# A change to a kernel

A Trainium2 kernel in raw Bass. Each change is traced through the code before it is run; then its result is given, and at the end why.

## The inputs

From the reference program:

~~~python
kernel_name = 'mk_lm_tower_d1_tok_ids1024_r4_c6f0f7'
~~~

The reference program's inputs, by name, type and shape:

~~~text
x: int32 [16, 128]
mask_BS_i2_0: int32 [16, 128]
L0_tok_W_word: float32 [30522, 256]
L0_tok_W_pos: float32 [128, 256]
L0_tok_W_seg: float32 [3, 256]
L0_tok_gamma: float32 [256]
L0_tok_beta: float32 [256]
L0_attn_Wq: float32 [256, 256]
L0_attn_Wkv: float32 [128, 256]
L0_attn_Wproj: float32 [256, 256]
L0_ffn_W_gate: float32 [256, 8]
L0_ffn_b_gate: float32 [8]
L0_ffn_W1: float32 [8, 256, 256]
L0_ffn_b1: float32 [8, 256]
L0_ffn_W2: float32 [8, 256, 256]
L0_ffn_b2: float32 [8, 256]
~~~

## The kernel

This version passes the check below. Parts that the changes do not touch are left out, as marked.

~~~python
from contextlib import ExitStack
import numpy as np
import concourse.bass as bass
from concourse import mybir
ALU = mybir.AluOpType
ACT = mybir.ActivationFunctionType
F32 = mybir.dt.float32
F32R = mybir.dt.float32r
BF16 = mybir.dt.bfloat16
I32 = mybir.dt.int32
U32 = mybir.dt.uint32
AX_X = mybir.AxisListType.X
P = 128
SEQS = 16
PAIRS = SEQS // 2
D = 256
KC = D // P
HEADS, KVH, HD = 16, 4, 16
REP = HEADS // KVH
QK = (HEADS + KVH) * HD
QKV = QK + KVH * HD
EXPERTS, TOPK = 8, 2
TOKENS = SEQS * P
CAP = TOKENS + P
SLOTS = TOKENS * TOPK // P + EXPERTS - 1
SPARE = EXPERTS - 1
ROW = D + 2
NO_TOKEN = float(1 << 20)
LN_EPS, NORM_EPS, TOK_EPS = 1e-5, 1e-6, 1e-6
MASKED = -1e30
SEGS, FIRST = 3, 3
HP = 32
LN_STEPS, NORM_STEPS, ROPE_STEPS, STAGE_STEPS = 14, 4, 3, 3
ROUTE_STEPS, CHOSEN_STEPS, TABLE_STEPS = 9, 2, 12
XBUF, YBUF, TBUF, CBUF, RBUF = 4, 4, 8, 8, 2
POS = [(2 * FIRST, 8), (8, 12), (12, SEQS)]
AHEAD = 3
C_ID, C_COS, C_SIN = 0, 128, 144
C_ECAP, C_EID = 160, 168
C_SLOT = 176
C_THR = C_SLOT + SLOTS
C_TRI = C_THR + SEQS
C_TOK = C_TRI + EXPERTS * EXPERTS
C_CS = C_TOK + SEQS
C_ROW = C_CS + P
C_WIDTH = C_ROW + 1
B_ID, B_BEFORE, B_ONES, B_MASK = 0, 128, 256, 384
B_WIDTH = 384 + REP * P
class SlotValues:
    def __init__(self, nc, table, engine, max_val):
        self.nc, self.table, self.engine, self.max_val, self.values = nc, table, engine, max_val, {}
    def fetch(self, a, b):
        if a < SLOTS:
            _, values = self.nc.values_load_multi_w_load_instructions(
                self.table[0:1, a:b], engines=[self.engine], min_val=0, max_val=self.max_val,
                skip_runtime_bounds_check_because="the table is worked out within the bounds")
            self.values = dict(zip(range(a, b), values)) | {k: v for k, v in self.values.items() if k > a - 6}
    def __call__(self, s):
        return self.values[s]
def attention_moe_program(nc, x_idx, seg_idx, w_word, w_pos, w_seg, gamma, beta, w_qkv, w_proj,
                          w_gate, b_gate, w1, b1, w2, b2, seg_rows, consts, consts_bf, out):
    x_rows = nc.dram_tensor("x_rows", (EXPERTS * CAP + SPARE * P, ROW), F32).ap()
    y_rows = nc.dram_tensor("y_rows", (TOPK * TOKENS, D), F32).ap()
    with ExitStack() as ctx:
        def sb(name, shape, dt=F32):
            return ctx.enter_context(nc.sbuf_tensor(name, shape, dt))
        def sem(name):
            return ctx.enter_context(nc.semaphore(name))
        def sems(name, count):
            return [sem(f"{name}{n}") for n in range(count)]
        cf = sb("cf", [P, C_WIDTH])
        cb = sb("cb", [P, B_WIDTH], BF16)
        ident = cf[:, C_ID:C_ID + P]
        gam = sb("gam", [P, D])
        bet = sb("bet", [P, D])
        bg = sb("bg", [P, EXPERTS])
        widx = sb("widx", [P, SEQS], I32)
        sidx = sb("sidx", [P, SEQS], I32)
        h = sb("h", [P, SEQS, D])
        rows = sb("rows", [P, 2 * RBUF, ROW])
        biases = sb("biases", [P, 2, EXPERTS * D])
        wq = sb("wq", [P, KC, QKV])
        wp = sb("wp", [P, KC, D])
        wg = sb("wg", [P, KC, EXPERTS])
        w1_hi = sb("w1_hi", [P, KC, EXPERTS * D], F32R)
        w1_lo = sb("w1_lo", [P, KC, EXPERTS * D], F32R)
        w2_hi = sb("w2_hi", [P, KC, EXPERTS * D], F32R)
        w2_lo = sb("w2_lo", [P, KC, EXPERTS * D], F32R)
        half = sb("half", [P, 2])
        tiny = sb("tiny", [P, 1])
        bn = sb("bn", [P, 2, 6])
        mv = sb("mv", [P, 2, 2])
        var_e = sb("var_e", [P, 2])
        rstd = sb("rstd", [P, 2])
        rstd2 = sb("rstd2", [P, 2])
        nmr2 = sb("nmr2", [P, 2])
        xn = sb("xn", [P, 2, 2, D])
        xT = sb("xT", [P, KC, 2, P])
        sq = sb("sq", [P, 2, QK])
        ss = sb("ss", [P, 2 * (HEADS + KVH)])
        lnss = sb("lnss", [P, 2 * (HEADS + KVH)])
        nrm = sb("nrm", [P, 2 * (HEADS + KVH)])
        inv = sb("inv", [P, 2 * (HEADS + KVH)])
        rn = sb("rn", [P, 2, 2 * (HEADS + KVH)])
        kcos = sb("kcos", [P, 2, KVH, HD])
        ksin = sb("ksin", [P, 2, KVH, HD])
        qst = sb("qst", [P, 2, 2, HEADS * HP])
        kst = sb("kst", [P, 2, 2, KVH * HP])
        vz = sb("vz", [P, 2, 2, KVH * HP])
        kT = sb("kT", [P, 2, P])
        qT = sb("qT", [P, 2, REP * P])
        prob = sb("prob", [P, 2, KVH, REP * P])
        yd = sb("yd", [P, 2, REP * P])
        rden = sb("rden", [P, 2 * HEADS])
        y = sb("y", [P, 2, D])
        yT = sb("yT", [P, KC, 2, P])
        x2T = sb("x2T", [P, KC, 2, P])
        xT_hi = sb("xT_hi", [P, KC, 2, P], F32R)
        xT_lo = sb("xT_lo", [P, KC, 2, P], F32R)
        yT_hi = sb("yT_hi", [P, KC, 2, P], F32R)
        yT_lo = sb("yT_lo", [P, KC, 2, P], F32R)
        sco = sb("sco", [P, 2, EXPERTS])
        top = sb("top", [P, SEQS, 8])
        topi = sb("topi", [P, 2, 8], U32)
        topf = sb("topf", [P, 2, TOPK])
        pick = sb("pick", [P, 2, TOPK, EXPERTS])
        chosen = sb("chosen", [P, 2, EXPERTS], BF16)
        seen = sb("seen", [P, 2, EXPERTS], BF16)
        place = sb("place", [P, 2, EXPERTS])
        picked = sb("picked", [P, 2, TOPK, EXPERTS])
        destf = sb("destf", [P, 2, TOPK])
        dest = sb("dest", [P, SEQS, TOPK], I32)
        pad_rows = sb("pad_rows", [P, ROW])
        bn3 = sb("bn3", [P, 2, 6])
        mv3 = sb("mv3", [P, 2, 2])
        rstd3 = sb("rstd3", [P, 2])
        nmr3 = sb("nmr3", [P, 2])
        var3 = sb("var3", [P, 2])
        cnt = sb("cnt", [P, EXPERTS])
        over = sb("over", [P, EXPERTS, SEQS])
        tiles = sb("tiles", [P, EXPERTS])
        before_e = sb("before_e", [P, EXPERTS, EXPERTS])
        ends = sb("ends", [P, EXPERTS])
        slot_e = sb("slot_e", [P, SLOTS])
        slot_0 = sb("slot_0", [P, SLOTS])
        slot_r = sb("slot_r", [P, SLOTS])
        slot_row = sb("slot_row", [P, SLOTS], I32)
        slot_col = sb("slot_col", [P, SLOTS], I32)
        pad_row = sb("pad_row", [P, EXPERTS], I32)
        second = sb("second", [P, TBUF])
        to_row = sb("to_row", [P, TBUF], I32)
        ps = ctx.enter_context(nc.psum_tensor("ps", [P, 8, 512], F32))
        table_in, masks_in, gate_in, norms_in = sem("table_in"), sem("masks_in"), sem("gate_in"), sem("norms_in")
        wq_in, wp_in, tiny_ready = sem("wq_in"), sem("wp_in"), sem("tiny_ready")
        word_ids_in, seg_ids_in, seg_rows_in = sem("word_ids_in"), sem("seg_ids_in"), sem("seg_rows_in")
        pos_rows_in = sem("pos_rows_in")
        seg_picked, seg_product, segments_summed = sem("seg_picked"), sem("seg_product"), sem("segments_summed")
        w1_in, w2_in, biases_in = sem("w1_in"), sem("w2_in"), sem("biases_in")
        positions_in = sems("positions_in", len(POS))
        words_added, segments_added = sems("words_added", SEQS), sems("segments_added", SEQS)
        half_ready, vz_ready, filled = sem("half_ready"), sem("vz_ready"), sem("filled")
        expert_weights_high, expert_weights_cut = sem("expert_weights_high"), sem("expert_weights_cut")
        embedding_steps, rstd_ready, rstd2_ready = sem("embedding_steps"), sem("rstd_ready"), sem("rstd2_ready")
        nmr2_ready, xn_ready = sem("nmr2_ready"), sem("xn_ready")
        x_transposed, x_copied = sem("x_transposed"), sem("x_copied")
        qkv_ready, squares_ready, values_ready = sem("qkv_ready"), sem("squares_ready"), sem("values_ready")
        squares_summed, near_norms, norm_steps = sem("squares_summed"), sem("near_norms"), sem("norm_steps")
        rotation_steps, k_staged, q_staged = sem("rotation_steps"), sem("k_staged"), sem("q_staged")
        k_transposed, k_copied = sem("k_transposed"), sem("k_copied")
        q_transposed, q_rotated = sems("q_transposed", 2), sems("q_rotated", 2)
        scores_ready, probs_ready = sems("scores_ready", 2), sems("probs_ready", 2)
        outputs_ready, outputs_copied = sems("outputs_ready", 2), sems("outputs_copied", 2)
        outputs_transposed, outputs_normalised = sems("outputs_transposed", 2), sem("outputs_normalised")
        y_transposed, y_copied = sem("y_transposed"), sem("y_copied")
        projected, residual_added = sem("projected"), sem("residual_added")
        x2_steps, x2_rstd_ready, nmr3_ready = sem("x2_steps"), sem("x2_rstd_ready"), sem("nmr3_ready")
        x2_ready = sem("x2_ready")
        x2_transposed, x2_copied = sem("x2_transposed"), sem("x2_copied")
        gate_ready, route_steps, seen_ready = sem("gate_ready"), sem("route_steps"), sem("seen_ready")
        chosen_ready, before_ready, places_ready = sem("chosen_ready"), sem("before_ready"), sem("places_ready")
        places_picked, dest_ready = sem("places_picked"), sem("dest_ready")
        rows_sent = sems("rows_sent", RBUF)
        totals_ready, totals_copied = sem("totals_ready"), sem("totals_copied")
        pad_row_ready, padding_written, table_steps = sem("pad_row_ready"), sem("padding_written"), sem("table_steps")
        slot_in, slot_transposed = sems("slot_in", XBUF), sem("slot_transposed")
        slot_high_ready, slot_low_ready = sem("slot_high_ready"), sem("slot_low_ready")
        up_ready, hidden_ready, hidden_transposed = sem("up_ready"), sem("hidden_ready"), sem("hidden_transposed")
        hidden_high_ready, hidden_low_ready = sem("hidden_high_ready"), sem("hidden_low_ready")
        down_ready, slot_out_ready = sem("down_ready"), sem("slot_out_ready")
        second_ready, to_row_ready = sem("second_ready"), sem("to_row_ready")
        slot_sent = sems("slot_sent", YBUF)
        outputs_in, mixed, out_written = sems("outputs_in", CBUF), sem("mixed"), sem("out_written")
        def bc(ap, n, axis):
            ap = ap.unsqueeze(axis)
            shape = list(ap.shape)
            shape[axis] = n
            return ap.broadcast_to(shape)
        def part(t, *shape):
            flat = t.rearrange("p a c -> p (a c)") if len(t.shape) == 3 else t.rearrange("p b a c -> p (b a c)")
            return flat[:, 0:shape[0] * shape[1]].rearrange("p (m n) -> p m n", m=shape[0])
        sq_f = sq.rearrange("p a n -> p (a n)")
        past = sq_f[:, 0:SLOTS * EXPERTS].rearrange("p (s e) -> p s e", e=EXPERTS)
        past_n = sq_f[:, SLOTS * EXPERTS:2 * SLOTS * EXPERTS].rearrange("p (s e) -> p s e", e=EXPERTS)
        slot_x, slot_y, hid = part(qst.rearrange("p b a n -> p (b a) n"), XBUF, ROW), part(yd, YBUF, D), y
        prob_f = prob.rearrange("p a g n -> p (a g n)")
        b1_f, b2_f = biases[:, 0, :], biases[:, 1, :]
        coming = prob_f.rearrange("p (c k d) -> p c k d", c=CBUF, k=TOPK)
        early = 2 * FIRST * P
        seg_ids, seg_one_hot = prob_f[0:SEGS, 0:early].bitcast(I32), prob_f[0:SEGS, early:2 * early]
        seg_table, pos_rows = y[0:SEGS, 0, :], h[:, SEQS - 1, :]
        def bank(n):
            return ps[:, n, :]
        S_BANK, QKV_BANK, SEG_BANK = 0, 4, (2, 3, 6)
        X_BANK, Q_BANK, K_BANK, V_BANK = 4, (3, 7), 0, (7, 1)
        HEADS_BANK, Y_BANK, PROJ_BANK = 6, 7, 6
        X2_BANK, GATE_BANK, PLACE_BANK = 2, 5, 6
        qk_ps = ps[:, QKV_BANK:QKV_BANK + 2, 0:QK]
        v_ps = ps[:, QKV_BANK:QKV_BANK + 2, QK:QKV].rearrange("p a (g d) -> p a g d", d=HD)
        y_ps = ps[:, HEADS_BANK:HEADS_BANK + 2, :].rearrange("p a (s c) -> p a s c", c=HP)
        vz_v = vz.rearrange("p b a (g c) -> p b a g c", c=HP)
        q_rows = qst.rearrange("p b a (s c) -> p b a s c", c=HP)
        k_rows = kst.rearrange("p b a (g c) -> p (b a g) c", c=HP)
        w1_f = [w1_hi.rearrange("p k n -> p (k n)"), w1_lo.rearrange("p k n -> p (k n)")]
        w2_f = [w2_hi.rearrange("p k n -> p (k n)"), w2_lo.rearrange("p k n -> p (k n)")]
        PIECES = PAIRS // 2
        PIECE = KC * EXPERTS * D // PIECES
        def live(p):
            return 0 <= p < PAIRS
        def write_padding(eng, first, end):
            eng.wait_ge(pad_row_ready, 1)
            _, ends = nc.values_load_multi_w_load_instructions(
                pad_row[0:1, first:end], engines=[eng.engine], min_val=0, max_val=EXPERTS * CAP - P,
                skip_runtime_bounds_check_because="an expert has between none and all of the tokens")
            for at in ends:
                eng.dma_start(x_rows[bass.ds(at, P), :], pad_rows[:]).then_inc(padding_written, 16)
        block = ctx.enter_context(nc.Block())
        @block.sync
        def _(sp):
            sp.dma_start(widx[:], x_idx).then_inc(word_ids_in, 16)
            def positions(n):
                a, b = POS[n]
                sp.dma_start(h[:, a:b, :], bc(w_pos, b - a, 1)).then_inc(positions_in[n], 16)
            sp.dma_start(seg_ids, seg_rows.partition_broadcast(SEGS)).then_inc(seg_rows_in, 16)
            sp.dma_start(seg_table, w_seg).then_inc(seg_rows_in, 16)
            sp.dma_start(pos_rows, w_pos).then_inc(pos_rows_in, 16)
            sp.dma_start(sidx[:], seg_idx).then_inc(seg_ids_in, 16)
            sp.dma_start(gam[:], gamma.partition_broadcast(P)).then_inc(norms_in, 16)
            sp.dma_start(bet[:], beta.partition_broadcast(P)).then_inc(norms_in, 16)
            for t in range(2 * FIRST - 2):
                sp.wait_ge(words_added[t], 16)
            for n in range(len(POS)):
                if POS[n][1] == SEQS:
                    sp.wait_ge(seg_product, FIRST)
                positions(n)
            sp.wait_ge(segments_added[7], 16)
            for dst, src, done in ((w1_lo, w1, w1_in), (w2_lo, w2, w2_in)):
                for k in range(KC):
                    sp.dma_start(dst[:, k, :].bitcast(F32).rearrange("p (e d) -> p e d", e=EXPERTS),
                                 src.rearrange("e (k p) d -> k p e d", p=P)[k]).then_inc(done, 16)
            sp.dma_start(b1_f, b1.rearrange("e d -> (e d)").partition_broadcast(P)).then_inc(biases_in, 16)
            sp.dma_start(b2_f, b2.rearrange("e d -> (e d)").partition_broadcast(P)).then_inc(biases_in, 16)
            sp.wait_ge(filled, 4)
            sp.dma_start(x_rows[EXPERTS * CAP:, :].rearrange("(n p) c -> p n c", p=P),
                         bc(pad_rows[:], SPARE, 1)).then_inc(padding_written, 16)
            write_padding(sp, 0, 4)
            sp.wait_ge(table_steps, TABLE_STEPS)
            def slot_at(s):
                return sp.value_load(slot_row[0:1, bass.ds(s, 1)], min_val=0, max_val=EXPERTS * CAP + (SPARE - 1) * P)
            def load_slot(row, n):
                sp.dma_start(slot_x[:, n, :], x_rows[bass.ds(row, P), :]).then_inc(slot_in[n], 16)
            def next_slot(s, n):
                row = slot_at(s)
                sp.wait_ge(slot_transposed, s - XBUF + 1)
                sp.wait_ge(to_row_ready, s - XBUF + 1)
                load_slot(row, n)
            first_rows = [slot_at(s) for s in range(XBUF)]
            sp.wait_ge(padding_written, 16 * (EXPERTS + 1))
            for n in range(RBUF):
                sp.wait_ge(rows_sent[n], 16 * 2 * TOPK * (PAIRS // RBUF))
            for s in range(XBUF):
                load_slot(first_rows[s], s)
            whole = SLOTS - SLOTS % XBUF
            with sp.Fori(XBUF, whole, XBUF) as s:
                for n in range(XBUF):
                    next_slot(s + n, n)
            for s in range(whole, SLOTS):
                next_slot(s, s % XBUF)
            for n in range(YBUF):
                sp.wait_ge(slot_sent[n], 16 * len(range(n, SLOTS, YBUF)))
            back = y_rows.rearrange("(k t p) d -> t p k d", k=TOPK, p=P)
            for t in range(SEQS):
                n = t % CBUF
                if t >= CBUF:
                    sp.wait_ge(mixed, 2 * (t - CBUF + 2 - t % 2))
                sp.dma_start(coming[:, n], back[t]).then_inc(outputs_in[n], 16)
        @block.gpsimd
        def _(pool):
            def gather(t, table, idx, done, op=ALU.add):
                nc.gpsimd.indirect_dma_start(
                    out=h[:, t, :], out_offset=None, in_=table,
                    in_offset=bass.IndirectOffsetOnAxis(ap=idx[:, t:t + 1], axis=0),
                    compute_op=op).then_inc(done, 16)
            def early_words(t):
                pool.wait_ge(word_ids_in, 16)
                gather(t, w_word, widx, words_added[t], ALU.bypass)
            def words(p):
                pool.wait_ge(word_ids_in, 16)
                for t in (2 * p, 2 * p + 1):
                    pool.wait_ge(positions_in[max(n for n, (a, b) in enumerate(POS) if a <= t)], 16)
                    gather(t, w_word, widx, words_added[t])
            def segments(p):
                pool.wait_ge(seg_ids_in, 16)
                for t in (2 * p, 2 * p + 1):
                    pool.wait_ge(words_added[t], 16)
                    gather(t, w_seg, sidx, segments_added[t])
            def power(out_ap, in_ap, done):
                pool.wait_ge(half_ready, 1)
                nc.gpsimd.tensor_tensor(out_ap, in_ap, half[:, 0:2], ALU.pow).then_inc(done, 1)
            def embedding_power(p):
                pool.wait_ge(embedding_steps, LN_STEPS * p + 5)
                power(rstd[:], var_e[:], rstd_ready)
            def attention_power(p):
                pool.wait_ge(embedding_steps, LN_STEPS * p + 14)
                if p >= 1:
                    pool.wait_ge(xn_ready, 2 * p)
                power(rstd2[:], var_e[:], rstd2_ready)
            def expert_power(p):
                pool.wait_ge(x2_steps, 5 * (p + 1))
                if p >= 1:
                    pool.wait_ge(x2_ready, 2 * p)
                power(rstd3[:], var3[:], x2_rstd_ready)
            def scatter(p):
                pool.wait_ge(dest_ready, p + 1)
                pool.wait_ge(x2_ready, 2 * (p + 1))
                for t in (2 * p, 2 * p + 1):
                    for k in range(TOPK):
                        nc.gpsimd.indirect_dma_start(
                            out=x_rows, out_offset=bass.IndirectOffsetOnAxis(ap=dest[:, t, k:k + 1], axis=0),
                            in_=rows[:, t % (2 * RBUF), :], in_offset=None).then_inc(rows_sent[p % RBUF], 16)
# ... lines 340 to 358 left out
            def send(n, t):
                nc.gpsimd.indirect_dma_start(
                    out=y_rows, out_offset=bass.IndirectOffsetOnAxis(ap=to_row[:, t:t + 1], axis=0),
                    in_=slot_y[:, n, :], in_offset=None, bounds_check=TOPK * TOKENS - 1,
                    oob_is_err=False).then_inc(slot_sent[n], 16)
            for s in range(SLOTS):
                pool.wait_ge(slot_out_ready, s + 1)
                pool.wait_ge(to_row_ready, s + 1)
                send(s % YBUF, s % TBUF)
        @block.tensor
        def _(pe):
            def split_product(out_ap, lhs, rhs):
                n = len(lhs)
                for k in range(n):
                    (ah, al), (bh, bl) = lhs[k], rhs[k]
                    nc.tensor.matmul(out_ap, ah, bh, start=k == 0, stop=False)
                    nc.tensor.matmul(out_ap, ah, bl, start=False, stop=False)
                    last = nc.tensor.matmul(out_ap, al, bh, start=False, stop=k == n - 1)
                return last
            def transpose_pair(n, src, done):
                for k in range(KC):
                    for a in range(2):
                        c = (2 * k + a) * P
                        last = nc.tensor.transpose(ps[:, n, c:c + P], src(a)[:, k * P:(k + 1) * P], ident)
                last.then_inc(done, 1)
            def q_transposes(p, a):
                pe.wait_ge(q_staged, STAGE_STEPS * (p + 1))
                if a == 0:
                    if live(p - 1):
                        pe.wait_ge(probs_ready[1], KVH * p)
                else:
                    if live(p - 1):
                        pe.wait_ge(outputs_copied[0], p)
                for j in range(REP):
                    last = nc.tensor.transpose(ps[:, Q_BANK[a], j * P:(j + 1) * P],
                                               qst[:, p % 2, a, j * P:(j + 1) * P], ident)
                last.then_inc(q_transposed[a], 1)
            def k_transposes(p):
                pe.wait_ge(k_staged, p + 1)
                if live(p - 1):
                    pe.wait_ge(probs_ready[1], KVH * p)
                for a in range(2):
                    last = nc.tensor.transpose(ps[:, K_BANK, a * P:(a + 1) * P], kst[:, p % 2, a, :], ident)
                last.then_inc(k_transposed, 1)
            def scores(p, a):
# ... lines 404 to 417 left out
                for g in range(KVH):
                    r = slice(HP * g, HP * g + HP)
                    nc.tensor.matmul(bank(S_BANK + g), kT[r, a, :], qT[r, a, :], start=True, stop=False)
                for g in range(KVH):
                    nc.tensor.matmul(bank(S_BANK + g), cb[:, B_ID:B_ID + P], cb[:, B_MASK:B_MASK + REP * P],
                                     start=False, stop=True).then_inc(scores_ready[a], 1)
            def values(p, a):
                pe.wait_ge(values_ready, p + 1)
                pe.wait_ge(vz_ready, 1)
                if a == 0:
                    if live(p - 1):
# ... lines 429 to 432 left out
                for g in range(KVH):
                    pe.wait_ge(probs_ready[a], KVH * p + g + 1)
                    ins = nc.tensor.matmul(ps[HP * g:HP * (g + 1), V_BANK[a], :], vz[:, p % 2, a, HP * g:HP * (g + 1)],
                                           prob[:, a, g, :], start=True, stop=True)
                ins.then_inc(outputs_ready[a], 1)
            def gate(p):
# ... lines 439 to 447 left out
                for a in range(2):
                    for k in range(KC):
                        last = nc.tensor.matmul(ps[:, GATE_BANK, EXPERTS * a:EXPERTS * (a + 1)], x2T[:, k, a, :],
                                                wg[:, k, :], start=(k == 0), stop=(k == KC - 1))
                last.then_inc(gate_ready, 1)
            def before(p):
                pe.wait_ge(chosen_ready, CHOSEN_STEPS * (p + 1))
                if live(p - 1):
                    pe.wait_ge(places_ready, p)
                if live(p + 1):
                    pe.wait_ge(residual_added, p + 2)
                if live(p + 2):
                    pe.wait_ge(outputs_normalised, 2 * (p + 3))
                o = ps[:, PLACE_BANK, 0:2 * EXPERTS]
                nc.tensor.matmul(o, cb[:, B_BEFORE:B_BEFORE + P], chosen.rearrange("p a e -> p (a e)"),
                                 start=True, stop=False)
                nc.tensor.matmul(o, cb[:, B_ONES:B_ONES + P], seen.rearrange("p a e -> p (a e)"),
                                 start=False, stop=True).then_inc(before_ready, 1)
            def output_transposes(p, a):
                pe.wait_ge(outputs_copied[a], p + 1)
                if a == 0:
                    if live(p - 1):
                        pe.wait_ge(residual_added, p)
                else:
                    if live(p + 1):
                        pe.wait_ge(q_rotated[1], p + 2)
                    pe.wait_ge(outputs_copied[0], p + 1)
                for j in range(REP):
                    last = nc.tensor.transpose(ps[:, HEADS_BANK + a, j * P:(j + 1) * P],
                                               yd[:, a, j * P:(j + 1) * P], ident)
                last.then_inc(outputs_transposed[a], 1)
            def expert_transposes(p):
                pe.wait_ge(x2_ready, 2 * (p + 1))
                if live(p + 2):
                    pe.wait_ge(probs_ready[1], KVH * (p + 3))
                if live(p - 1):
                    pe.wait_ge(x2_copied, p)
                transpose_pair(X2_BANK, lambda a: rows[:, 2 * (p % RBUF) + a, 0:D], x2_transposed)
            def normalised_transposes(p):
                pe.wait_ge(outputs_normalised, 2 * (p + 1))
                pe.wait_ge(outputs_normalised, 2 * (p + 1))
                transpose_pair(Y_BANK, lambda a: y[:, a, :], y_transposed)
            def projection(p):
                pe.wait_ge(y_copied, p + 1)
                if p == 0:
                    pe.wait_ge(wp_in, 16)
                if live(p - 2):
                    pe.wait_ge(places_ready, p - 1)
                pe.wait_ge(outputs_normalised, 2 * (p + 1))
                for a in range(2):
                    for k in range(KC):
                        last = nc.tensor.matmul(ps[:, PROJ_BANK, a * D:(a + 1) * D], yT[:, k, a, :], wp[:, k, :],
                                                start=(k == 0), stop=(k == KC - 1))
                last.then_inc(projected, 1)
            def attention_transposes(p):
                pe.wait_ge(xn_ready, 2 * (p + 1))
                if p == 0:
                    pe.wait_ge(table_in, 16)
                if live(p - 1):
                    pe.wait_ge(values_ready, p)
                    pe.wait_ge(rotation_steps, ROPE_STEPS * p)
                    pe.wait_ge(q_staged, STAGE_STEPS * p)
                transpose_pair(X_BANK, lambda a: xn[:, p % 2, a, :], x_transposed)
            def queries_keys_values(p):
                pe.wait_ge(x_copied, p + 1)
                if p == 0:
                    pe.wait_ge(wq_in, 16)
                if live(p - 4):
                    pe.wait_ge(route_steps, ROUTE_STEPS * (p - 4) + 1)
                if live(p - 1):
                    pe.wait_ge(values_ready, p)
                    pe.wait_ge(rotation_steps, ROPE_STEPS * p)
                    pe.wait_ge(q_staged, STAGE_STEPS * p)
                pe.wait_ge(x_copied, p + 1)
                for a in range(2):
                    for k in range(KC):
                        last = nc.tensor.matmul(ps[:, QKV_BANK + a, 0:QKV], xT[:, k, a, :], wq[:, k, :],
                                                start=(k == 0), stop=(k == KC - 1))
                last.then_inc(qkv_ready, 1)
            def segment_rows(p):
                for a in range(2):
                    t = 2 * p + a
                    o = ps[:, SEG_BANK[p], a * D:(a + 1) * D]
                    nc.tensor.matmul(o, ident, pos_rows, start=True, stop=False)
                    last = nc.tensor.matmul(o, seg_one_hot[:, t * P:(t + 1) * P], seg_table, start=False, stop=True)
                last.then_inc(seg_product, 1)
            pe.wait_ge(pos_rows_in, 16)
            pe.wait_ge(table_in, 16)
            pe.wait_ge(seg_rows_in, 32)
            pe.wait_ge(seg_picked, 1)
            for p in range(FIRST - 1):
                segment_rows(p)
            for i in range(-1, PAIRS + 3):
                if live(i - 3):
                    expert_transposes(i - 3)
                if live(i - 1):
                    values(i - 1, 1)
                if live(i):
                    q_transposes(i, 0)
                    q_transposes(i, 1)
                if live(i - 3):
                    gate(i - 3)
                if live(i - 1):
                    output_transposes(i - 1, 0)
                if live(i + 1):
                    attention_transposes(i + 1)
                if live(i):
                    scores(i, 0)
                if live(i - 1):
                    output_transposes(i - 1, 1)
                if live(i + 1):
                    queries_keys_values(i + 1)
                if i == -1:
                    segment_rows(FIRST - 1)
                if live(i - 3):
                    before(i - 3)
                if live(i - 1):
                    normalised_transposes(i - 1)
                if live(i):
                    scores(i, 1)
                    values(i, 0)
                if live(i - 1):
                    projection(i - 1)
                if live(i + 1):
                    k_transposes(i + 1)
            pe.wait_ge(places_ready, PAIRS)
            nc.tensor.matmul(ps[:, PLACE_BANK, 0:EXPERTS], cb[:, B_ONES:B_ONES + P], seen[:, 1, :],
                             start=True, stop=False)
            nc.tensor.matmul(ps[:, PLACE_BANK, 0:EXPERTS], cb[:, B_ONES:B_ONES + P], chosen[:, 1, :],
                             start=False, stop=True).then_inc(totals_ready, 1)
            SX, SH, ST, SY = 0, 2, 4, 6
            def slot_transposes(s, b, n):
                pe.wait_ge(slot_in[n], (s // XBUF + 1) * 16)
                if s >= 2:
                    pe.wait_ge(slot_high_ready, s - 1)
                    pe.wait_ge(slot_low_ready, s - 1)
                for k in range(KC):
                    last = nc.tensor.transpose(ps[:, SX + b, k * P:(k + 1) * P],
                                               slot_x[:, n, k * P:(k + 1) * P], ident)
                last.then_inc(slot_transposed, 1)
            def up(s, b, col):
                pe.wait_ge(slot_high_ready, s + 1)
                pe.wait_ge(slot_low_ready, s + 1)
                if s >= 2:
                    pe.wait_ge(hidden_ready, s - 1)
                split_product(ps[:, SH + b, 0:D], [(xT_hi[:, k, b, :], xT_lo[:, k, b, :]) for k in range(KC)],
                              [(w1_hi[:, k, bass.ds(col, D)], w1_lo[:, k, bass.ds(col, D)]) for k in range(KC)]
                              ).then_inc(up_ready, 1)
            def hidden_transposes(s, b):
                pe.wait_ge(hidden_ready, s + 1)
                if s >= 2:
                    pe.wait_ge(hidden_high_ready, s - 1)
                    pe.wait_ge(hidden_low_ready, s - 1)
                for k in range(KC):
                    last = nc.tensor.transpose(ps[:, ST + b, k * P:(k + 1) * P], hid[:, b, k * P:(k + 1) * P], ident)
                last.then_inc(hidden_transposed, 1)
            def down(s, b, col):
                pe.wait_ge(hidden_high_ready, s + 1)
                pe.wait_ge(hidden_low_ready, s + 1)
                if s == 0:
                    pe.wait_ge(expert_weights_cut, 16)
                if s >= 2:
                    pe.wait_ge(slot_out_ready, s - 1)
                split_product(ps[:, SY + b, 0:D], [(yT_hi[:, k, b, :], yT_lo[:, k, b, :]) for k in range(KC)],
                              [(w2_hi[:, k, bass.ds(col, D)], w2_lo[:, k, bass.ds(col, D)]) for k in range(KC)]
                              ).then_inc(down_ready, 1)
# ... lines 614 to 629 left out
        def _(act):
# ... lines 631 to 637 left out
            def copy(out_ap, in_ap, done):
                nc.scalar.activation(out_ap, in_ap, ACT.Copy).then_inc(done, 1)
            def pair_of(n):
                return ps[:, n, :].rearrange("p (k a t) -> p k a t", k=KC, a=2)
            def probabilities(p, a):
                act.wait_ge(norm_steps, NORM_STEPS * (p + 1))
                if p >= 1:
                    act.wait_ge(outputs_ready[a], p)
                for g in range(KVH):
                    act.wait_ge(scores_ready[a], KVH * p + g + 1)
                    c = a * (HEADS + KVH) + HEADS + g
                    nc.scalar.activation(prob[:, a, g, :], bank(S_BANK + g), ACT.Exp,
                                         scale=rn[:, p % 2, c:c + 1]).then_inc(probs_ready[a], 1)
            def outputs(p, a):
                act.wait_ge(outputs_ready[a], p + 1)
                if p >= 1:
                    act.wait_ge(outputs_transposed[a], p)
                copy(yd[:, a, :], bank(V_BANK[a]), outputs_copied[a])
            def normalised(p):
                act.wait_ge(nmr2_ready, p + 1)
                if p >= 2:
                    act.wait_ge(x_transposed, p - 1)
                for a in range(2):
                    nc.scalar.activation(xn[:, p % 2, a, :], h[:, 2 * p + a, :], ACT.Identity,
                                         bias=nmr2[:, a:a + 1], scale=rstd2[:, a:a + 1]).then_inc(xn_ready, 1)
            def attention_input(p):
                act.wait_ge(x_transposed, p + 1)
                if p >= 1:
                    act.wait_ge(qkv_ready, p)
                copy(xT[:], pair_of(X_BANK), x_copied)
            def keys(p):
                act.wait_ge(k_transposed, p + 1)
                if p >= 1:
                    for a in range(2):
                        act.wait_ge(scores_ready[a], KVH * p)
                copy(kT.rearrange("p a t -> p (a t)"), bank(K_BANK)[:, 0:2 * P], k_copied)
            def squares(p):
                act.wait_ge(qkv_ready, p + 1)
                if p >= 1:
                    act.wait_ge(squares_summed, p)
                nc.scalar.activation(sq[:], qk_ps, ACT.Square).then_inc(squares_ready, 1)
            def value_columns(p):
                act.wait_ge(qkv_ready, p + 1)
                if p >= 2:
                    for a in range(2):
                        act.wait_ge(outputs_ready[a], p - 1)
                if p == 0:
                    act.wait_ge(vz_ready, 1)
                copy(vz_v[:, p % 2, :, :, 0:HD], v_ps, values_ready)
            def roots(p):
                act.wait_ge(squares_summed, p + 1)
                act.wait_ge(tiny_ready, 1)
                nc.scalar.activation(lnss[:], ss[:], ACT.Ln, bias=tiny[:]).then_inc(near_norms, 1)
                act.wait_ge(near_norms, 2 * p + 1)
                nc.scalar.activation(nrm[:], lnss[:], ACT.Exp, scale=0.5).then_inc(near_norms, 1)
            def expert_rows(p):
                act.wait_ge(nmr3_ready, p + 1)
                if p >= RBUF:
                    act.wait_ge(rows_sent[p % RBUF], 16 * 2 * TOPK * (p // RBUF))
                    act.wait_ge(x2_transposed, p - 1)
                for a in range(2):
                    nc.scalar.activation(rows[:, 2 * (p % RBUF) + a, 0:D], h[:, 2 * p + a, :], ACT.Identity,
                                         bias=nmr3[:, a:a + 1], scale=rstd3[:, a:a + 1]).then_inc(x2_ready, 1)
            def expert_input(p):
                act.wait_ge(x2_transposed, p + 1)
                if p >= 1:
                    act.wait_ge(gate_ready, p)
                copy(x2T[:], pair_of(X2_BANK), x2_copied)
            def projection_input(p):
                act.wait_ge(y_transposed, p + 1)
                if p >= 1:
                    act.wait_ge(projected, p)
                copy(yT[:], pair_of(Y_BANK), y_copied)
            def high_weights(i):
                parts, c = (w1_f, w2_f)[i // PIECES], i % PIECES
                act.wait_ge((w1_in, w2_in)[i // PIECES], 16 * KC)
                copy(parts[0][:, c * PIECE:(c + 1) * PIECE], parts[1][:, c * PIECE:(c + 1) * PIECE].bitcast(F32),
                     expert_weights_high)
            for i in range(-1, PAIRS + 3):
                if live(i):
                    keys(i)
                if live(i - 3):
                    expert_input(i - 3)
                if live(i + 1):
                    normalised(i + 1)
                if live(i - 1):
                    outputs(i - 1, 1)
                    high_weights(i - 1)
                if live(i + 1):
                    attention_input(i + 1)
                if live(i):
                    probabilities(i, 0)
                if live(i - 2):
                    expert_rows(i - 2)
                if live(i + 1):
                    squares(i + 1)
                    value_columns(i + 1)
                if live(i - 1):
                    projection_input(i - 1)
                if live(i + 1):
                    roots(i + 1)
                if live(i):
                    probabilities(i, 1)
                    outputs(i, 0)
            write_padding(act, 4, EXPERTS)
            def slot_copy(dst, n, done):
                copy(dst, ps[:, n, 0:D].rearrange("p (k t) -> p k t", k=KC), done)
            def rows_high(s, b, reused=True):
                act.wait_ge(slot_transposed, s + 1)
                if reused:
                    act.wait_ge(up_ready, s - 1)
                    act.wait_ge(slot_low_ready, s - 1)
                slot_copy(xT_hi[:, :, b, :], b, slot_high_ready)
            def hidden_high(s, b, reused=True):
                act.wait_ge(hidden_transposed, s + 1)
                if reused:
                    act.wait_ge(down_ready, s - 1)
                    act.wait_ge(hidden_low_ready, s - 1)
                nc.scalar.activation(yT_hi[:, :, b, :], ps[:, 4 + b, 0:D].rearrange("p (k t) -> p k t", k=KC),
                                     ACT.Relu).then_inc(hidden_high_ready, 1)
            for s in range(2):
                rows_high(s, s, reused=False)
            for s in range(2):
                rows_high(s + 2, s)
                hidden_high(s, s, reused=False)
            whole = SLOTS - 2 - SLOTS % 2
            with act.Fori(2, whole, 2) as s:
                for b in range(2):
                    rows_high(s + b + 2, b)
                    hidden_high(s + b, b)
            for s in range(whole, SLOTS):
                if s + 2 < SLOTS:
                    rows_high(s + 2, s % 2)
                hidden_high(s, s % 2)
            for t in range(0, SEQS, 2):
                act.wait_ge(mixed, 2 * (t + 2))
                act.dma_start(out.rearrange("t p d -> p t d")[:, t:t + 2], h[:, t:t + 2, :]).then_inc(out_written, 16)
            act.wait_ge(out_written, 16 * PAIRS)
        @block.vector
        def _(dve):
            V = nc.vector
            V.memset(half[:], -0.5).then_inc(half_ready, 1)
            V.memset(tiny[:], 1e-30).then_inc(tiny_ready, 1)
            V.memset(seen[:], 0.0).then_inc(seen_ready, 1)
            V.memset(vz[:], 0.0).then_inc(filled, 1)
            V.memset(pad_rows[:, 0:D], 0.0).then_inc(filled, 1)
            V.memset(pad_rows[:, D:D + 1], NO_TOKEN).then_inc(filled, 1)
            V.memset(pad_rows[:, D + 1:ROW], 0.0).then_inc(filled, 1)
            dve.wait_ge(filled, 4)
            V.memset(vz_v[:, :, :, :, HD:HD + 1], 1.0).then_inc(vz_ready, 1)
            dve.wait_ge(seg_rows_in, 32)
            dve.wait_ge(table_in, 16)
            V.tensor_scalar(seg_one_hot, seg_ids, cf[0:SEGS, C_ROW:C_ROW + 1], None, ALU.is_equal).then_inc(seg_picked, 1)
            def low_weights(parts, c, high):
                a, b = c * PIECE, (c + 1) * PIECE
                dve.wait_ge(expert_weights_high, high)
                V.tensor_tensor(parts[1][:, a:b], parts[1][:, a:b].bitcast(F32), parts[0][:, a:b].bitcast(F32),
                                ALU.subtract).then_inc(expert_weights_cut, 2)
            def statistics(src, bn_, mv_, var_, eps, steps, base):
                for a in range(2):
                    V.bn_stats(bn_[:, a, :], src(a)).then_inc(steps, 1)
                for a in range(2):
                    dve.wait_ge(steps, base + 1 + a)
                    V.bn_aggr(mv_[:, a, :], bn_[:, a, :]).then_inc(steps, 1)
                dve.wait_ge(steps, base + 4)
                V.tensor_scalar(var_[:], mv_[:, :, 1], eps, None, ALU.add).then_inc(steps, 1)
            def add_segments(p):
                x = h[:, 2 * p:2 * p + 2, :]
                for t in (2 * p, 2 * p + 1):
                    dve.wait_ge(words_added[t], 16)
                dve.wait_ge(seg_product, p + 1)
                V.tensor_tensor(x, x, ps[:, SEG_BANK[p], :].rearrange("p (a d) -> p a d", a=2),
                                ALU.add).then_inc(segments_summed, 1)
            def embedding_statistics(p):
                if p < FIRST:
                    dve.wait_ge(segments_summed, p + 1)
                else:
                    for t in (2 * p, 2 * p + 1):
                        dve.wait_ge(segments_added[t], 16)
                statistics(lambda a: h[:, 2 * p + a, :], bn, mv, var_e, TOK_EPS, embedding_steps, LN_STEPS * p)
            def embedding_centred(p):
                if p == 0:
                    dve.wait_ge(norms_in, 32)
                for a in range(2):
                    x = h[:, 2 * p + a, :]
                    V.scalar_tensor_tensor(x, x, mv[:, a, 0:1], gam[:], ALU.subtract, ALU.mult).then_inc(embedding_steps, 1)
            def embedding_scaled(p):
                dve.wait_ge(rstd_ready, p + 1)
                for a in range(2):
                    x = h[:, 2 * p + a, :]
                    dve.wait_ge(embedding_steps, LN_STEPS * p + 6 + a)
                    V.scalar_tensor_tensor(x, x, rstd[:, a:a + 1], bet[:], ALU.mult, ALU.add).then_inc(embedding_steps, 1)
            def attention_statistics(p):
                dve.wait_ge(embedding_steps, LN_STEPS * p + 9)
                statistics(lambda a: h[:, 2 * p + a, :], bn, mv, var_e, LN_EPS, embedding_steps, LN_STEPS * p + 9)
            def attention_means(p):
                dve.wait_ge(rstd2_ready, p + 1)
                if p >= 1:
                    dve.wait_ge(xn_ready, 2 * p)
                V.scalar_tensor_tensor(nmr2[:], mv[:, :, 0], -1.0, rstd2[:], ALU.mult, ALU.mult).then_inc(nmr2_ready, 1)
            cos = bc(bc(cf[:, C_COS:C_COS + HD], KVH, 1), 2, 1)
            sin_a = bc(bc(cf[:, C_SIN:C_SIN + HD // 2], KVH, 1), 2, 1)
            sin_b = bc(bc(cf[:, C_SIN + HD // 2:C_SIN + HD], KVH, 1), 2, 1)
            turn = bc(cf[:, C_CS:C_CS + P], REP, 1)
            heads = lambda ap: ap.rearrange("p a (s d) -> p a s d", d=HD)
            q_ps, k_ps = heads(qk_ps)[:, :, 0:HEADS], heads(qk_ps)[:, :, HEADS:]
            def rotate_keys(p):
                dve.wait_ge(values_ready, p + 1)
                if p == 0:
                    dve.wait_ge(table_in, 16)
                V.tensor_tensor(kcos[:], k_ps, cos, ALU.mult).then_inc(rotation_steps, 1)
                V.tensor_tensor(ksin[:, :, :, 0:8], k_ps[:, :, :, 8:16], sin_a, ALU.mult).then_inc(rotation_steps, 1)
                V.tensor_tensor(ksin[:, :, :, 8:16], k_ps[:, :, :, 0:8], sin_b, ALU.mult).then_inc(rotation_steps, 1)
                dve.wait_ge(rotation_steps, ROPE_STEPS * (p + 1))
                if p >= 2:
                    dve.wait_ge(k_transposed, p - 1)
                n = 2 * KVH
                V.tensor_tensor(k_rows[:, n * (p % 2):n * (p % 2 + 1), :].rearrange("p n (c d) -> p n c d", c=2),
                                bc(kcos.rearrange("p a g d -> p (a g) d"), 2, 2),
                                bc(ksin.rearrange("p a g d -> p (a g) d"), 2, 2), ALU.add).then_inc(k_staged, 1)
            def squared_norms(p):
                dve.wait_ge(squares_ready, p + 1)
                V.tensor_reduce(ss[:], sq.rearrange("p a (s d) -> p (a s) d", d=HD), AX_X,
                                ALU.add).then_inc(squares_summed, 1)
# ... lines 862 to 874 left out
            def stage_queries(p):
                b = p % 2
                dve.wait_ge(norm_steps, NORM_STEPS * (p + 1))
                if p >= 2:
                    for a in range(2):
                        dve.wait_ge(q_transposed[a], p - 1)
                rn_v = rn[:, b, :].rearrange("p (a s) -> p a s", a=2)[:, :, 0:HEADS]
                V.tensor_tensor(q_rows[:, b, :, :, 0:16], q_ps, bc(rn_v, HD, 3), ALU.mult).then_inc(q_staged, 1)
                V.tensor_tensor(q_rows[:, b, :, :, 16:24], q_ps[:, :, :, 8:16], bc(rn_v, HD // 2, 3),
                                ALU.mult).then_inc(q_staged, 1)
                V.tensor_tensor(q_rows[:, b, :, :, 24:32], q_ps[:, :, :, 0:8], bc(rn_v, HD // 2, 3),
                                ALU.mult).then_inc(q_staged, 1)
            def rotate_queries(p, a):
                dve.wait_ge(q_transposed[a], p + 1)
                if p >= 1:
                    dve.wait_ge(scores_ready[a], KVH * p)
                V.tensor_tensor(qT[:, a, :].rearrange("p (j t) -> p j t", j=REP),
                                ps[:, Q_BANK[a], :].rearrange("p (j t) -> p j t", j=REP), turn,
                                ALU.mult).then_inc(q_rotated[a], 1)
            def normalise_outputs(p):
                for a in range(2):
                    dve.wait_ge(outputs_transposed[a], p + 1)
                V.reciprocal(rden.rearrange("p (a s) -> p a s", a=2), y_ps[:, :, :, HD]).then_inc(outputs_normalised, 1)
                dve.wait_ge(outputs_normalised, 2 * p + 1)
                if p >= 1:
                    dve.wait_ge(y_transposed, p)
                V.tensor_tensor(heads(y[:]), y_ps[:, :, :, 0:HD], bc(rden.rearrange("p (a s) -> p a s", a=2), HD, 3),
                                ALU.mult).then_inc(outputs_normalised, 1)
            def residual(p):
                dve.wait_ge(projected, p + 1)
                x = h[:, 2 * p:2 * p + 2, :]
                V.tensor_tensor(x, x, ps[:, PROJ_BANK, :].rearrange("p (a d) -> p a d", a=2),
                                ALU.add).then_inc(residual_added, 1)
            def expert_statistics(p):
                dve.wait_ge(residual_added, p + 1)
                statistics(lambda a: h[:, 2 * p + a, :], bn3, mv3, var3, LN_EPS, x2_steps, 5 * p)
            def expert_means(p):
                dve.wait_ge(x2_rstd_ready, p + 1)
                if p >= 1:
                    dve.wait_ge(x2_ready, 2 * p)
                V.scalar_tensor_tensor(nmr3[:], mv3[:, :, 0], -1.0, rstd3[:], ALU.mult,
                                       ALU.mult).then_inc(nmr3_ready, 1)
# ... lines 917 to 945 left out
            def places(p):
                dve.wait_ge(before_ready, p + 1)
                V.tensor_tensor(place[:], ps[:, PLACE_BANK, 0:2 * EXPERTS].rearrange("p (a e) -> p a e", a=2),
                                bc(cf[:, C_ECAP:C_ECAP + EXPERTS], 2, 1), ALU.add).then_inc(places_ready, 1)
                dve.wait_ge(places_ready, p + 1)
                V.tensor_tensor(picked[:], pick[:], bc(place[:], TOPK, 2), ALU.mult).then_inc(places_picked, 1)
                dve.wait_ge(places_picked, 2 * p + 1)
                V.tensor_reduce(destf[:], picked[:], AX_X, ALU.add).then_inc(places_picked, 1)
                dve.wait_ge(places_picked, 2 * p + 2)
                V.tensor_copy(dest[:, 2 * p:2 * p + 2, :], destf[:]).then_inc(dest_ready, 1)
# ... lines 956 to 1024 left out
            def slot_lo(dst, n, hi, done):
                V.tensor_tensor(dst, ps[:, n, 0:D].rearrange("p (k t) -> p k t", k=KC), hi.bitcast(F32),
                                ALU.subtract).then_inc(done, 1)
# ... lines 1028 to 1076 left out
def constants():
# ... lines 1078 to 1081 left out
    cf[:, C_COS:C_COS + HD] = np.tile(np.cos(angle), 2)
# ... lines 1083 to 1089 left out
    cf[:, C_CS:C_CS + P] = np.tile(np.concatenate([cf[:, C_COS:C_COS + HD], cf[:, C_SIN:C_SIN + HD]], 1), KVH).T
# ... lines 1091 to 1095 left out
    cb[:, B_MASK:] = np.tile(np.where(np.arange(P)[:, None] > np.arange(P), MASKED, 0.0), REP)
    return cf, cb.astype(mybir.dt.np(BF16))
def kernel(**inputs):
# ... lines 1099 to 1114 left out
    args = [nc.dram_tensor(k, v.shape, mybir.dt.from_np(v.dtype), kind="ExternalInput").ap() for k, v in arrays.items()]
    out = nc.dram_tensor("out", (SEQS, P, D), F32, kind="ExternalOutput").ap()
# ... lines 1117 to 1120 left out
~~~

## The check

Each version is built for the chip and then run in the instruction-level simulator with its race detector on. The run must end, and the outputs must be finite and agree with the reference within bounds. A version can fail by a data race, a semaphore race, a deadlock, NaN or inf, wrong values, a read of memory that it has not written, or a refusal by the build. The simulator fills memory that was never written with NaN and refuses most reads of bytes that still belong to an earlier tile.

## Change 1, to the kernel above

~~~diff
--- before.py
+++ after.py
@@ -224,6 +224,7 @@
         w2_f = [w2_hi.rearrange("p k n -> p (k n)"), w2_lo.rearrange("p k n -> p (k n)")]
         PIECES = PAIRS // 2
         PIECE = KC * EXPERTS * D // PIECES
+        vz_flat = vz.rearrange("p b a n -> p (b a n)")
         def live(p):
             return 0 <= p < PAIRS
         def write_padding(eng, first, end):
@@ -531,6 +532,9 @@
                     nc.tensor.matmul(o, ident, pos_rows, start=True, stop=False)
                     last = nc.tensor.matmul(o, seg_one_hot[:, t * P:(t + 1) * P], seg_table, start=False, stop=True)
                 last.then_inc(seg_product, 1)
+            pe.wait_ge(filled, 1)
+            for n in range(4):
+                nc.tensor.matmul(ps[:, SEG_BANK[0], :], vz_flat[:, 0:P], vz_flat, start=True, stop=True)
             pe.wait_ge(pos_rows_in, 16)
             pe.wait_ge(table_in, 16)
             pe.wait_ge(seg_rows_in, 32)
~~~

### Trace

1. The diff has two hunks.
   - Hunk one adds `vz_flat = vz.rearrange("p b a n -> p (b a n)")`, a view over the whole of `vz` (`[P, 2, 2, KVH * HP]`).
   - Hunk two, at the head of the PE stream, adds `pe.wait_ge(filled, 1)` and four matmuls. They write `ps[:, SEG_BANK[0], :]` (bank 2), with `vz_flat[:, 0:P]` stationary and `vz_flat` moving. They carry no increment.

2. Shapes. `KVH * HP` is 4 * 32 = 128, so `vz_flat` is `[128, 512]` F32. The stationary operand is `[128, 128]`, the moving one `[128, 512]`, and the output 512 fp32, which is 2 KiB. The Trainium skill's PSUM page limits one matmul output to one bank, which this just fills. Both inputs are in SBUF and the output is in PSUM, so the operands are legal. No new memory is allocated, and `vz` and `SEG_BANK` are defined before use.

3. Does `filled` at 1 mean that `vz` is zeroed? The printed increments of `filled` are all on DVE, in this order: `V.memset(vz[:], 0.0).then_inc(filled, 1)`, then three memsets of `pad_rows`. VectorE is a strict FIFO, and each increment is attached to its own engine instruction. The first increment therefore belongs to the `vz` memset. The other waits on `filled` are for 4, the full total: DVE's own, and SP's before the padding DMA. Value 1 is thus tied to one producer, and all 512 columns have been written with 0.0 by then. No unwritten bytes are read and no ambiguous wait arises.

4. Who else writes `vz`, and is each such write ordered against the new reads? There are two printed writers after the zero fill.
   - `copy(vz_v[:, p % 2, :, :, 0:HD], v_ps, values_ready)` on ACT follows `act.wait_ge(qkv_ready, p + 1)`. PE raises `qkv_ready` on the last matmul of `queries_keys_values`, behind the four new matmuls. The PE page says matmuls start and complete in program order, so that write comes after the reads.
   - `V.memset(vz_v[:, :, :, :, HD:HD + 1], 1.0).then_inc(vz_ready, 1)` on DVE writes column 16 of each 32-wide group, that is columns 16, 48, 80, ... 496 of `vz_flat`. The new moving operand reads all of these, and the stationary operand reads 16, 48, 80 and 112.

5. What orders the second writer against the new reads? Its only guard is `dve.wait_ge(filled, 4)`, which DVE's own four memsets satisfy. Before it, DVE has no wait on anything PE produces. PE for its part waits only for `filled` to reach 1, not for `vz_ready`. Walking the first trip:
   - DVE finishes the `vz` memset, and `filled` is 1. PE may issue matmul 0.
   - DVE runs the `pad_rows` memsets (256 columns, 1 column, 1 column), and `filled` becomes 2, 3, 4.
   - DVE passes its wait and writes 1.0 into column 16 and its peers.
   - PE meanwhile streams matmuls 0 to 3, each reading columns 0 to 511 of `vz`.

   No semaphore edge runs from the matmuls to that memset, as DVE has no wait before it on anything PE produces. None runs from the memset to the matmuls, since PE first waits on `vz_ready` in `values`. The accesses overlap in bytes, one is a write, and they are unordered. The times coincide as well: four 512-column matmuls take longer than one 256-column memset followed by two tiny ones.

6. Does bank 2 carry a further fault? The next PE writer is `segment_rows(0)`, with `o = ps[:, SEG_BANK[p], a * D:(a + 1) * D]` and `start=True`. It is on the same queue, so its writes land later, overwrite, and clear the bits. Columns 0:256 and 256:512 are both covered. The DVE reader `add_segments(0)` waits for `seg_product`, raised after that. Whatever the new matmuls sum, 0 or counts of ones, is discarded, and stays finite.

7. Does the added wait risk a cycle? DVE reaches the `vz` memset without a wait on PE, so `filled` at 1 always arrives. The later PE waits `pos_rows_in`, `table_in`, `seg_rows_in` and `seg_picked` are unchanged.

8. Weighing. Values, bank 2, legality and progress hold. The one fault is step 5: PE reads every column of `vz` while the DVE memset of 1.0 writes column 16 of each group, with no order in either direction. It exists on every schedule, since no semaphore path joins the two. The forecast is that the race detector reports a data race on `vz` at the start of the run.

Verdict before the run: it fails with a data race (chance of passing: 4 in 100).

### Result

The version failed with a data race.

~~~text
RaceCondition: Single-core race (core 0)
WRITE(vz) without proper synchronization with prior op READ(vz) which is PE instruction #4, but this WRITE is only synchronized with PE instructions through #0.
Prior Instruction I-856 :  PE Matmult out=[dt.float32@ps_set+1024:[[4096, 128], [1, 512]]] in=[dt.float32@vz_set:[[512, 128], [1, 512]], dt.float32@vz_set:[[512, 128], [1, 128]]] start_tensor_calc=True stop_tensor_calc=True tile_size=(128, 128) tile_position=(0, 0) 
Current Instruction I-4554 : DVE Memset wait:S[filled]>=4 out=[dt.float32@vz_set+16:[[512, 128], [32, 16]]] mode=Const constant=1065353216  update:S[vz_ready]++1
~~~

## Trying a fix

Step 5 found this fault. The message's prior READ(vz), PE instruction #4, is one of the unsignalled added matmuls; its WRITE(vz) is the DVE memset at offset 16, step 32, count 16, behind `filled` >= 4. Waiting for `vz_ready` supplies the missing order without moving DVE's work.

~~~diff
--- before.py
+++ after.py
@@ -533,5 +533,5 @@
                     last = nc.tensor.matmul(o, seg_one_hot[:, t * P:(t + 1) * P], seg_table, start=False, stop=True)
                 last.then_inc(seg_product, 1)
-            pe.wait_ge(filled, 1)
+            pe.wait_ge(vz_ready, 1)
             for n in range(4):
                 nc.tensor.matmul(ps[:, SEG_BANK[0], :], vz_flat[:, 0:P], vz_flat, start=True, stop=True)
~~~

`vz_ready` is raised once, by the memset of 1.0, which itself follows `filled` at 4, so every byte read is written and ordered. DVE reaches it without needing PE, so no cycle arises. The later ACT writes of `vz` stay behind `qkv_ready`, raised after these matmuls. Bank 2 then holds finite sums, which `segment_rows(0)` overwrites on the same queue. The remaining risk is a second fault hidden by the first; none appears in the printed lines. Chance of passing: 95 in 100.

The patched version passed the check.

The run confirms that waiting for `vz_ready` closes the race and that no second fault shows in this check; the patched version was not run on a chip. The patch cures the fault and keeps all four matmuls. It holds them back until the three `pad_rows` memsets and the memset of 1.0 are done. No other printed place needs mending: the `vz` reads in `values` already wait for `vz_ready`.

## Why change 1 failed

A wait orders only what comes before the increment it counts. The zero fill's increment says nothing of a second write to the same bytes, and a write after a read needs its own path from that read. Before the change, PE's only printed reads of `vz`, in `values`, stood behind `pe.wait_ge(vz_ready, 1)`, so the memset of 1.0 came first.

The skill pages say engines run in parallel and unsynced access to the same memory is a real hazard, so the order is undefined on a chip too. But the product in bank 2 is overwritten by `segment_rows(0)` with `start=True`, so a wrong output there is unlikely (not run).

The trace in hindsight. The forecast was right. Step 5 decided it, with step 4 naming the second writer.

Step 5's timing claim is not settled by the message, which reports missing order and no times. In the patched version the matmuls read the ones as well as the zeros, so bank 2 briefly holds 128 wherever a column of ones meets another. That run passed, which bears out step 6: `segment_rows(0)` overwrites the product. Steps 3 and 4 speak of printed writers only; lines of the PE, ACT and DVE streams are left out.

To carry over. When added instructions read a buffer early, list every other write to those bytes and give each an order against the reads: before them, by a wait on an increment that comes after that write, or after them, by a wait on an increment that comes after the reads have completed, as the ACT writes of `vz` have in `qkv_ready`. A wait for the first fill orders nothing against a second fill by the same engine.
